# A change to a kernel

A Trainium2 kernel in raw Bass. Each change is traced through the code before it is run; then its result is given, and at the end why.

## The inputs

The reference program's inputs, by name, type and shape:

~~~text
x: float32 [8, 256, 512]
ctx_2048: float32 [8, 256, 512]
L0_xattn_Wh: float32 [4, 128, 128]
L0_xattn_wg_w: float32 [512, 512]
L0_xattn_wo_w: float32 [512, 512]
L0_xattn_gn_gamma: float32 [512]
L0_xattn_gn_beta: float32 [512]
L0_ffn_w1: float32 [1408, 512]
L0_ffn_w2: float32 [512, 1408]
L0_ffn_w3: float32 [1408, 512]
L1_xattn_Wi: float32 [1536, 16]
L1_xattn_bi: float32 [16]
L1_xattn_Wf: float32 [1536, 16]
L1_xattn_bf: float32 [16]
L1_xattn_ln_scale: float32 [512]
L1_ffn_norm_w: float32 [512]
L1_ffn_gate_w: float32 [32, 512]
L1_ffn_w13: float32 [32, 512, 512]
L1_ffn_w2: float32 [32, 256, 512]
L1_ffn_shared_gate_w: float32 [512, 256]
L1_ffn_shared_up_w: float32 [512, 256]
L1_ffn_shared_down_w: float32 [256, 512]
~~~

## The kernel

This version passes the check below. Parts that the changes do not touch are left out, as marked.

~~~python
from contextlib import ExitStack, contextmanager
import numpy as np
import concourse.bass as bass
from concourse import mybir
ALU = mybir.AluOpType
ACT = mybir.ActivationFunctionType
AX = mybir.AxisListType
F32 = mybir.dt.float32
BF16 = mybir.dt.bfloat16
I32 = mybir.dt.int32
U32 = mybir.dt.uint32
ds = bass.ds
P = 128
B, S, D = 8, 256, 512
KD = D // P
CB = S // P
T = B * S
NT = T // P
# ... lines 19 to 32 left out
NE, TOPK, FI = 32, 4, 256
CAP = 2 * T * TOPK // NE
RT = CAP // P
KI = FI // P
ROUTES = NE * RT
class Steps:
    def __init__(self, eng, sem):
        self.eng, self.sem, self.n, self.base = eng, sem, 0, 0
    def did(self, ins):
        ins.then_inc(self.sem, 1)
        self.n += 1
    def settle(self):
        self.eng.wait_ge(self.sem, self.base + self.n)
    def then(self, ins):
        self.did(ins)
        self.settle()
    @contextmanager
    def loop(self, lo, hi, per):
        before = self.n
        with self.eng.Fori(lo, hi) as i:
            self.base, self.n = (i - lo) * per + before, 0
            yield i
            assert self.n == per, f"{self.sem}: {self.n} steps in a round"
        self.base, self.n = 0, before + (hi - lo) * per
def shape_constants():
# ... lines 58 to 67 left out
    ident = np.eye(P, dtype=np.float32)
    future = np.where(r[:, None] <= r[None, :], 0.0, MASKED).astype(np.float32)
    before = (r[:, None] < r[None, :]).astype(np.float32)
# ... lines 71 to 76 left out
def program(nc, a, out, upto=99):
    with ExitStack() as top:
        held = [ExitStack(), []]
        def sem(name):
            held[1].append(held[0].enter_context(nc.semaphore(name)))
            return held[1][-1]
# ... lines 83 to 85 left out
                def _(pool):
                    nums = sorted(s.num for s in held[1])
                    runs = [n for n in nums if n - 1 not in nums]
                    for lo in runs:
                        hi = next(n for n in range(lo, 257) if n not in nums)
                        pool.sem_clear(range(lo, hi))
            held[0].close()
            held[:] = [ExitStack(), []]
        def scratch_dram(name, shape, dt=F32):
            return nc.dram_tensor(name, shape, dt, kind="Internal").ap()
        def psum(st, name, shape, dt=F32):
            return st.enter_context(nc.psum_tensor(name, shape, dt))
        def sbuf(st, name, shape, dt=F32):
            return st.enter_context(nc.sbuf_tensor(name, shape, dt))
        x = sbuf(top, "x_res", [P, NT, D])
        ident = sbuf(top, "ident", [P, P])
        powers = sbuf(top, "powers", [P, 2])
        x_rows = a["x"].rearrange("b (c p) d -> p (b c) d", p=P)
        ctx_rows = a["ctx_2048"].rearrange("b (c p) d -> p (b c) d", p=P)
        with ExitStack() as st:
            tern = {n: sbuf(st, f"tern_{n}", [P, KF * D], BF16) for n in ("w1", "w3", "w2")}
            w_mean = sbuf(st, "w_mean", [P, 3])
            raw = sbuf(st, "raw", [P, KF * D])
            with ExitStack() as sr:
                retention(nc, sr, sem, sbuf, psum, a, x, x_rows, ctx_rows, ident, powers, tern, w_mean, raw, upto)
            if upto >= 2:
                bit_ffn(nc, st, sem, sbuf, psum, x, ident, powers, tern, w_mean)
        clear_semaphores()
        if upto >= 3:
            with ExitStack() as st:
                mlstm(nc, st, sem, sbuf, psum, scratch_dram, a, x, ctx_rows, ident, powers, upto)
        if upto >= 4:
            with ExitStack() as st:
                experts(nc, st, sem, sbuf, psum, scratch_dram, a, x, ident, powers, out)
        else:
            dumped = sem("dumped")
            with nc.Block() as block:
                @block.sync
                def _(sp):
                    sp.dma_start(out.rearrange("b (c p) d -> p (b c) d", p=P), x[:]).then_inc(dumped, 16)
                    sp.wait_ge(dumped, 16)
        held[0].close()
class Norm:
# ... lines 129 to 136 left out
    def stats(self, steps, sources, eps):
# ... lines 138 to 144 left out
        self.nc.vector.tensor_scalar(self.ve[:, 0:len(sources)], self.mv[:, 0:len(sources), 1], eps, None,
                                     ALU.add).then_inc(self.var_ready, 1)
    def power(self, pool, powers, n, lanes):
        pool.wait_ge(self.var_ready, n)
        self.nc.gpsimd.tensor_tensor(self.rstd[:, 0:lanes], self.ve[:, 0:lanes],
                                     powers[:, 0:1].to_broadcast([P, lanes]), ALU.pow).then_inc(self.rstd_ready, 1)
def retention(nc, st, sem, sbuf, psum, a, x, x_rows, ctx_rows, ident, powers, tern, w_mean, raw, upto):
# ... lines 152 to 162 left out
    def load_raw(eng, j):
        src = a[f"L0_ffn_{names[j]}"].rearrange("(j p) d -> p j d", p=P)
        eng.dma_start(raw[:].rearrange("p (j d) -> p j d", j=src.shape[1]), src).then_inc(raw_in, 16)
    def abs_sum(act, j):
        act.wait_ge(raw_in, 16 * (j + 1))
        nc.scalar.activation(tern[names[j]][:], raw[:], ACT.Abs, accum_out=rsum[:, j:j + 1]).then_inc(abs_done, 1)
# ... lines 169 to 177 left out
    with ExitStack() as sa:
# ... lines 179 to 187 left out
        xt = sbuf(sa, "xt", [P, KD, S])
# ... lines 189 to 195 left out
        fill_done, dve_step = sem("fill_done"), sem("r_dve_step")
        setup_ps, setup_sb = sem("setup_ps"), sem("setup_sb")
        xn_ready, xt_ps, ct_ps, xt_sb, ct_sb = (sem(n) for n in ("xn_ready", "xt_ps", "ct_ps", "xt_sb", "ct_sb"))
        q_ps, v_ps, w_ps, q_sb, v_sb, w_sb = (sem(n) for n in ("q_ps", "v_ps", "w_ps", "q_sb", "v_sb", "w_sb"))
        scored, a_ready, ctx_used = sem("scored"), sem("a_ready"), sem("ctx_used")
        block = sa.enter_context(nc.Block())
        @block.sync
        def _(sp):
            sp.dma_start(x[:, 0:CB, :], x_rows[:, 0:CB, :]).then_inc(x_in[0], 16)
            sp.dma_start(ident[:], a["consts"][:, C_ID:C_ID + P]).then_inc(ident_in, 16)
# ... lines 206 to 220 left out
        def _(pool):
            steps = Steps(pool, pool_step)
            nc.gpsimd.memset(zeros[:], 0.0).then_inc(fill_done, 1)
            nc.gpsimd.memset(powers[:, 0:1], -0.5).then_inc(fill_done, 1)
            nc.gpsimd.memset(powers[:, 1:2], -1.0).then_inc(fill_done, 1)
            nc.gpsimd.memset(ones[:], 1.0).then_inc(fill_done, 1)
            pool.wait_ge(fill_done, 4)
            norm.power(pool, powers, 1, CB)
            with pool.Fori(0, B - 1) as b:
                norm.power(pool, powers, b + 2, CB)
            ternary(pool, steps, 0)
# ... lines 232 to 289 left out
        def _(pe):
# ... lines 291 to 304 left out
            def turn(dst, src, done):
                for k in range(KD):
                    last = nc.tensor.transpose(dst[:, k * P:(k + 1) * P], src[:, k * P:(k + 1) * P], ident[:])
                last.then_inc(done, 1)
# ... lines 309 to 354 left out
    with ExitStack() as sb_:
# ... lines 356 to 364 left out
        wo_in, dve_step = sem("wo_in"), sem("gn_dve_step")
        o_ps, y_ready, y_ps, y_scaled, z_ready, p_ps, x_added = (
            sem(n) for n in ("o_ps", "y_ready", "y_ps", "y_scaled", "z_ready", "p_ps", "x_added"))
        block = sb_.enter_context(nc.Block())
        @block.sync
        def _(sp):
            sp.dma_start(wo[:], a["L0_xattn_wo_w"].rearrange("(k p) n -> p k n", p=P)).then_inc(wo_in, 16)
            sp.dma_start(gam[:], a["L0_xattn_gn_gamma"].rearrange("(k p) -> p k", p=P),
                         allow_slow_non_contiguous=True).then_inc(wo_in, 16)
            sp.dma_start(bet[:], a["L0_xattn_gn_beta"].rearrange("(k p) -> p k", p=P),
                         allow_slow_non_contiguous=True).then_inc(wo_in, 16)
            load_raw(sp, 1)
            sp.wait_ge(pool_step, 2 * ROUND_STEPS)
            load_raw(sp, 2)
        @block.gpsimd
        def _(pool):
            steps = Steps(pool, pool_step)
            steps.n = ROUND_STEPS
            norm.power(pool, powers, 1, CB)
            norm.power(pool, powers, 2, CB)
            ternary(pool, steps, 1)
            with pool.Fori(2, B) as b:
                norm.power(pool, powers, b + 1, CB)
            ternary(pool, steps, 2)
# ... lines 389 to 441 left out
        def _(dve):
            steps = Steps(dve, dve_step)
            def normalise(b):
# ... lines 445 to 447 left out
                for c in range(CB):
                    nc.vector.tensor_scalar(y[:, c, :], o_bank[c][:], norm.mv[:, c, 0:1], norm.rstd[:, c:c + 1],
                                            ALU.subtract, ALU.mult).then_inc(y_ready, 1)
            def gate(b):
                for c in range(CB):
                    dve.wait_ge(y_scaled, 2 * b + c + 1)
                    z = zt[:, c, :].rearrange("p (k n) -> p k n", n=P)
                    nc.vector.tensor_tensor(z, z, wt[:, :, ds(S * b + c * P, P)], ALU.mult).then_inc(z_ready, 1)
            def residual(b):
                for c in range(CB):
                    dve.wait_ge(p_ps, 2 * b + c + 1)
                    nc.vector.tensor_tensor(x[:, ds(CB * b + c, 1), :], x[:, ds(CB * b + c, 1), :], p_bank[c][:],
                                            ALU.add).then_inc(x_added, 1)
            normalise(0)
            with steps.loop(0, B - 1, 4) as b:
                gate(b)
                normalise(b + 1)
                residual(b)
            gate(B - 1)
            residual(B - 1)
def bit_ffn(nc, st, sem, sbuf, psum, x, ident, powers, tern, w_mean):
    w1t = sbuf(st, "w1t", [P, KD, F0], BF16)
    w3t = sbuf(st, "w3t", [P, KD, F0], BF16)
    w2t = sbuf(st, "w2t", [P, KF, D], BF16)
    identb = sbuf(st, "identb", [P, P], BF16)
    xn = sbuf(st, "f_xn", [P, D])
    big = sbuf(st, "f_big", [P, 1])
    deq = sbuf(st, "f_deq", [P, 2])
# ... lines 476 to 494 left out
    dve_step, act_step = sem("f_dve_step"), sem("f_act_step")
# ... lines 496 to 502 left out
    for src, dst in (("w1", w1t), ("w3", w3t)):
        for k in range(KD):
            for j0 in range(0, KF, KA):
                n = min(KA, KF - j0)
                jobs.append(([tern[src][:, (j0 + j) * D + k * P:(j0 + j) * D + (k + 1) * P] for j in range(n)],
                             dst[:, k, j0 * P:(j0 + n) * P].rearrange("p (j n) -> p j n", n=P)))
    for f0 in range(0, KF, 2):
        n = min(2, KF - f0)
        jobs.append(([tern["w2"][:, m * F0 + (f0 + j) * P:m * F0 + (f0 + j + 1) * P] for j in range(n) for m in range(KD)],
                     w2t[:, f0:f0 + n, :].rearrange("p f (m n) -> p (f m) n", n=P)))
    block = st.enter_context(nc.Block())
    @block.gpsimd
    def _(pool):
        norm.power(pool, powers, 1, 1)
        with pool.Fori(1, NT) as t:
            norm.power(pool, powers, t + 1, 1)
    @block.tensor
    def _(pe):
        pe.wait_ge(idb_ready, 1)
        for n, (pieces, _) in enumerate(jobs):
# ... lines 523 to 534 left out
        def up(t, first=False):
            pe.wait_ge(xqt_sb, t + 1)
            for bank, wgt, done, freed in ((g_bank, w1t, g_ps, sil_ready), (u_bank, w3t, u_ps, u_used)):
                if not first:
                    pe.wait_ge(freed, t)
                for n in range(3):
                    lo, hi = 512 * n, min(512 * n + 512, F0)
                    for k in range(KD):
                        last = nc.tensor.matmul(bank[:, n, 0:hi - lo], xqt[:, k, :], wgt[:, k, lo:hi],
                                                start=k == 0, stop=k == KD - 1)
                last.then_inc(done, 1)
        def down(t):
            pe.wait_ge(hq_ready, t + 1)
            for k in range(KF):
                last = nc.tensor.transpose(tab[:, k, :] if k < KA else tbb[:, k - KA, :], hq[:, k * P:(k + 1) * P], identb[:])
                if k == KA - 1:
                    last.then_inc(hta_ps, 1)
            last.then_inc(htb_ps, 1)
            pe.wait_ge(hta_sb, t + 1)
            pe.wait_ge(htb_sb, t + 1)
            for k in range(KF):
                last = nc.tensor.matmul(ta[:], hqt[:, k, :], w2t[:, k, :], start=k == 0, stop=k == KF - 1)
            last.then_inc(o_ps, 1)
        turn_x(0)
        up(0, first=True)
# ... lines 560 to 573 left out
    def _(act):
        for n, (pieces, dst) in enumerate(jobs):
            if n % 2:
                act.wait_ge(wt_ps, n + 1)
                nc.scalar.copy(dst, (tab, tbb)[n % 2][:, 0:len(pieces), :]).then_inc(wt_sb[n % 2], 1)
        def copy_x(t):
            act.wait_ge(xqt_ps, t + 1)
            nc.scalar.copy(xqt[:], tbb[:, 0:KD, :]).then_inc(xqt_sb, 1)
# ... lines 582 to 587 left out
        def copy_h(t):
            act.wait_ge(hta_ps, t + 1)
            nc.scalar.copy(hqt[:, 0:KA, :], tab[:, 0:KA, :]).then_inc(hta_sb, 1)
            act.wait_ge(htb_ps, t + 1)
            nc.scalar.copy(hqt[:, KA:KF, :], tbb[:, 0:KF - KA, :]).then_inc(htb_sb, 1)
# ... lines 593 to 605 left out
    def _(dve):
        steps = Steps(dve, dve_step)
        nc.vector.tensor_copy(identb[:], ident[:]).then_inc(idb_ready, 1)
# ... lines 609 to 660 left out
def mlstm(nc, st, sem, sbuf, psum, scratch_dram, a, x, ctx_rows, ident, powers, upto):
# ... lines 662 to 669 left out
    with ExitStack() as sa:
# ... lines 671 to 681 left out
        stored = [sem(f"m_stored{u}") for u in range(2)]
        dve_step, xn_ready, xt_ps, ct_ps, xt_sb, ct_sb, g_ps, g_sb = (
            sem("m_" + n) for n in ("dve_step", "xn_ready", "xt_ps", "ct_ps", "xt_sb", "ct_sb", "g_ps", "g_sb"))
        block = sa.enter_context(nc.Block())
        @block.sync
        def _(sp):
# ... lines 688 to 695 left out
            def store(b, u):
                sp.wait_ge(xt_sb, 2 * b + 2)
                sp.dma_start(qt_d[ds(b, 1)].rearrange("b p n -> p (b n)"),
                             qt[:, u].rearrange("p k n -> p (k n)")).then_inc(stored[u], 16)
                sp.wait_ge(ct_sb, 2 * b + 2)
                sp.dma_start(kt_d[ds(b, 1)].rearrange("b p n -> p (b n)"),
                             kt[:, u].rearrange("p k n -> p (k n)")).then_inc(stored[u], 16)
                sp.wait_ge(g_sb, b + 1)
                for k in range(2):
                    sp.dma_start(gate_d[k, ds(b, 1)].rearrange("b h s -> (b h) s"),
                                 gts[k * NH:(k + 1) * NH, u, :]).then_inc(stored[u], 16)
# ... lines 707 to 716 left out
        def _(pool):
            with pool.Fori(0, B) as b:
                norm.power(pool, powers, b + 1, CB)
# ... lines 720 to 800 left out
    with ExitStack() as sg:
# ... lines 802 to 804 left out
        i_in, soft_ready, fl_in, dve_step, act_step, g_ready, fl_ready, t_ps, t_sb, negm_ready, negm_out = (
            sem("d_" + n) for n in ("i_in", "soft_ready", "fl_in", "dve_step", "act_step", "g_ready", "fl_ready",
                                    "t_ps", "t_sb", "negm_ready", "negm_out"))
        block = sg.enter_context(nc.Block())
        @block.sync
        def _(sp):
            sp.dma_start(fg[:], gate_d[1].rearrange("b h s -> (b h) s")).then_inc(i_in, 16)
            sp.dma_start(ig[:], gate_d[0].rearrange("b h s -> (b h) s")).then_inc(i_in, 16)
            sp.wait_ge(negm_ready, 1)
            sp.dma_start(negm_d, negm[:]).then_inc(negm_out, 16)
            sp.wait_ge(negm_out, 16)
        @block.scalar
        def _(act):
            steps = Steps(act, act_step)
            act.wait_ge(i_in, 32)
            steps.then(nc.scalar.activation(soft[:], fg[:], ACT.Abs))
            steps.then(nc.scalar.activation(soft[:], soft[:], ACT.Exp, scale=-1.0))
            nc.scalar.activation(soft[:], soft[:], ACT.Ln, bias=1.0).then_inc(soft_ready, 1)
            act.wait_ge(fl_in, 1)
            nc.scalar.activation(fl[:], fl[:], ACT.Exp, scale=-1.0).then_inc(fl_ready, 1)
# ... lines 825 to 840 left out
        def _(pe):
            for n, (src, ready) in enumerate(((g, g_ready), (fl, fl_ready))):
                pe.wait_ge(ready, 1)
                for c in range(CB):
                    last = nc.tensor.transpose(tg[:, (2 * n + c) * P:(2 * n + c + 1) * P], src[:, c * P:(c + 1) * P], ident[:])
                last.then_inc(t_ps, 1)
    GR = 2 * NG
    with ExitStack() as sh:
# ... lines 849 to 867 left out
        cst_in = sem("h_cst_in")
# ... lines 869 to 874 left out
        block = sh.enter_context(nc.Block())
# ... lines 876 to 901 left out
        def _(pool):
# ... lines 903 to 930 left out
            pool.sem_inc(x_added, OPEN_X)
# ... lines 932 to 938 left out
        def _(act):
# ... lines 940 to 948 left out
            def take(i, k):
# ... lines 950 to 953 left out
                nc.scalar.copy(hr[:, u, :, HG * g4:HG * (g4 + 1), :], pvb[par][:]).then_inc(h_sb, 1)
# ... lines 955 to 957 left out
            act.sem_inc(d_ready, OPEN_D)
            act.sem_inc(h_sb, OPEN_H)
# ... lines 960 to 971 left out
        def _(pe):
# ... lines 973 to 992 left out
            pe.sem_inc(pv_ps, OPEN_PV)
# ... lines 994 to 1002 left out
        def _(dve):
            steps = Steps(dve, dve_step)
            dve.wait_ge(cst_in, 32)
            def weigh(i, k):
# ... lines 1007 to 1010 left out
                nc.vector.scalar_tensor_tensor(cm[:, par], qk[:, :, 0:3 * P], float(DH) ** -0.5,
                                               dm[:, par].rearrange("p j c n -> p j (c n)"),
                                               ALU.mult, ALU.mult).then_inc(c_ready, 1)
            def divide(b, u, i):
# ... lines 1015 to 1020 left out
                nc.vector.tensor_tensor(hb[:], hr[:, u, :, :, 0:DH], nrm[:].unsqueeze(3).to_broadcast([P, CB, NH, DH]),
                                        ALU.mult).then_inc(h_read, 1)
                dve.wait_ge(h_read, OPEN_R + b + 1)
                steps.then(nc.vector.tensor_reduce(mu[:], hb[:], AX.X, ALU.add))
                nc.vector.tensor_scalar(mu[:], mu[:], 1.0 / DH, None, ALU.mult).then_inc(hc_in, 1)
            def variance(b):
                dve.wait_ge(sq_ready, b + 1)
                steps.then(nc.vector.tensor_reduce(var[:], sq[:], AX.X, ALU.add))
                nc.vector.tensor_scalar(var[:], var[:], 1.0 / DH, M_EPS, ALU.mult, ALU.add).then_inc(var_ready, 1)
            dve.sem_inc(c_ready, OPEN_C)
            dve.sem_inc(h_read, OPEN_R)
            with steps.loop(0, B // 2, 12) as i:
                for k in range(GR):
                    weigh(i, k)
                    if k == NG + 1:
                        divide(2 * i, 0, i)
                    if k == NG + 3:
                        variance(2 * i)
                divide(2 * i + 1, 1, i)
                variance(2 * i + 1)
def experts(nc, st, sem, sbuf, psum, scratch_dram, a, x, ident, powers, out):
    r_d = scratch_dram("r_d", [T, D])
    eo_d = scratch_dram("eo_d", [NE * CAP, D])
    logits = sbuf(st, "logits", [P, NT, NE])
# ... lines 1045 to 1050 stand in the diff
    w13_in = [sem(f"w13_in{u}") for u in range(2)]
    w2_in = [sem(f"w2_in{u}") for u in range(2)]
    def load_w13(eng, e, u):
        eng.dma_start(w13[:, u], a["L1_ffn_w13"][ds(e, 1)].rearrange("e (k p) f -> p (e k) f", p=P)).then_inc(w13_in[u], 16)
    def load_w2(eng, e, u):
        eng.dma_start(w2[:, u], a["L1_ffn_w2"][ds(e, 1)].rearrange("e (k p) f -> p (e k) f", p=P)).then_inc(w2_in[u], 16)
    with ExitStack() as sa:
        nw = sbuf(sa, "norm_w", [P, D])
        gw = sbuf(sa, "gate_w", [NE, D])
        gwt = sbuf(sa, "gate_wt", [P, KD, NE])
        sg = sbuf(sa, "sh_gate", [P, KD, FI])
# ... lines 1062 to 1071 left out
        av = sbuf(sa, "e_av", [P, KI, S])
# ... lines 1073 to 1078 left out
        (e_in, w_in, gwt_ps, gwt_sb, dve_step, xl_ready, base_ready, ms_ready, me_ready, rr_ready, r_ready, r_free,
         r_ps, rt_sb, l_ps, l_sb, g_ps, u_ps, sil_ready, av_ready, d_ps, added) = (
            sem("e_" + n) for n in ("in", "w_in", "gwt_ps", "gwt_sb", "dve_step", "xl_ready", "base_ready", "ms_ready",
# ... lines 1082 to 1085 left out
        block = sa.enter_context(nc.Block())
        @block.sync
        def _(sp):
# ... lines 1089 to 1097 left out
            sp.sem_inc(r_free, OPEN)
            with sp.Fori(0, B // 2) as i:
                for u in range(2):
                    b = 2 * i + u
                    sp.wait_ge(r_ready, b + 1)
                    sp.dma_start(r_d[ds(S * b, S), :].rearrange("(c p) d -> p c d", p=P), r[:, u]).then_inc(r_out[u], 16)
                    sp.wait_ge(r_out[u], 16 * i + 16)
                    sp.sem_inc(r_free, 1)
        @block.gpsimd
        def _(pool):
            pool.sem_inc(base_ready, OPEN)
            with pool.Fori(0, B) as b:
                norm.power(pool, powers, b + 1, CB)
                pool.wait_ge(me_ready, b + 1)
                nc.gpsimd.tensor_tensor(rr[:], me[:], powers[:, 0:1].to_broadcast([P, CB]), ALU.pow).then_inc(rr_ready, 1)
                pool.wait_ge(xl_ready, b + 1)
                xb = x[:, ds(CB * b, CB), :]
                nc.gpsimd.tensor_tensor(xb, xb, xl[:], ALU.add).then_inc(base_ready, 1)
        @block.vector
        def _(dve):
            steps = Steps(dve, dve_step)
            dve.sem_inc(av_ready, OPEN)
            dve.wait_ge(gwt_ps, 1)
            nc.vector.tensor_copy(gwt[:], lbank[:, 0:KD * NE].rearrange("p (k n) -> p k n", n=NE)).then_inc(gwt_sb, 1)
            dve.wait_ge(e_in, 32)
            def prepare(b, u):
# ... lines 1124 to 1131 left out
                nc.vector.tensor_scalar(me[:], ms[:], 1.0 / D, M_EPS, ALU.mult, ALU.add).then_inc(me_ready, 1)
# ... lines 1133 to 1138 left out
            def finish(b):
                dve.wait_ge(l_ps, b + 1)
                nc.vector.tensor_copy(logits[:, ds(CB * b, CB), :],
                                      lbank[:, 0:CB * NE].rearrange("p (c n) -> p c n", n=NE)).then_inc(l_sb, 1)
# ... lines 1143 to 1145 left out
                nc.vector.tensor_tensor(av[:], gsil[:], ubank[:], ALU.mult).then_inc(av_ready, 1)
# ... lines 1147 to 1153 left out
            dve.sem_inc(added, 1)
            dve.sem_inc(l_sb, 1)
# ... lines 1156 to 1163 left out
        def _(act):
# ... lines 1165 to 1169 left out
            def silu(b):
# ... lines 1171 to 1175 left out
                act.wait_ge(av_ready, OPEN + b)
                nc.scalar.activation(gsil[:], gbank[:], ACT.Silu).then_inc(sil_ready, 1)
# ... lines 1178 to 1183 left out
        def _(pe):
# ... lines 1185 to 1188 left out
            pe.sem_inc(r_ps, OPEN)
            pe.sem_inc(d_ps, OPEN)
            pe.wait_ge(gwt_sb, 1)
            pe.wait_ge(w_in, 48)
            def batch(b, u):
# ... lines 1194 to 1211 left out
                pe.wait_ge(av_ready, OPEN + b + 1)
# ... lines 1213 to 1221 left out
    with ExitStack() as sr:
# ... lines 1223 to 1234 left out
        offs = sbuf(sr, "rt_offs", [P, NT, NE])
        pos = sbuf(sr, "rt_pos", [P, NT, NE])
        prod = sbuf(sr, "rt_prod", [P, TOPK, NT, NE])
        pk = sbuf(sr, "rt_pk", [P, NT, TOPK])
        pi = sbuf(sr, "rt_pi", [P, NT, TOPK], I32)
        li = sbuf(sr, "rt_li", [P, NT, TOPK], I32)
        bi = sbuf(sr, "rt_bi", [P, NT, TOPK], I32)
        lo = sbuf(sr, "rt_lo", [P, NT * TOPK])
        hi = sbuf(sr, "rt_hi", [P, NT * TOPK])
        inb = sbuf(sr, "rt_inb", [P, NT * TOPK])
        sf = sbuf(sr, "rt_sf", [P, NT * TOPK])
        ohlo = sbuf(sr, "rt_ohlo", [P, 2, TOPK, P])
        ohhi = sbuf(sr, "rt_ohhi", [P, 2, TOPK, P])
# ... lines 1248 to 1257 stand in the diff
        def _(sp):
            sp.dma_start(cst[:], a["consts"][:, C_BEF:C_ALL]).then_inc(cst_in, 16)
        @block.gpsimd
        def _(pool):
            nc.gpsimd.memset(onesb[:], 1.0).then_inc(fills, 1)
            nc.gpsimd.memset(zerob[:], 0.0).then_inc(fills, 1)
        @block.scalar
        def _(act):
            act.wait_ge(ex_in, 1)
            nc.scalar.activation(ex[:], ex[:], ACT.Exp).then_inc(ex_ready, 1)
        @block.tensor
        def _(pe):
            pe.sem_inc(hot_used, 2)
            pe.wait_ge(fills, 2)
            nc.tensor.matmul(tab[:], zerob[:], zerob[:], start=True, stop=False, skip_group_check=True)
# ... lines 1273 to 1278 stand in the diff
                    for k in range(TOPK):
                        last = nc.tensor.matmul(tab[:], ohlo[:, u, k, :], ohhi[:, u, k, :], start=False, stop=False,
                                                skip_group_check=True)
                    last.then_inc(hot_used, 1)
        @block.vector
        def _(dve):
            steps = Steps(dve, dve_step)
            dve.wait_ge(cst_in, 16)
            nc.vector.tensor_copy(beforeb[:], bef).then_inc(mask_ready, 1)
            for t in range(NT):
                steps.did(nc.vector.max(m8[:, t, :], logits[:, t, :]))
# ... lines 1290 to 1292 left out
            nc.vector.tensor_tensor(ex[:], m8[:, :, 0:TOPK], m8[:, :, 0:1].to_broadcast([P, NT, TOPK]),
                                    ALU.subtract).then_inc(ex_in, 1)
            steps.settle()
            steps.then(nc.vector.tensor_copy(ef[:], i8[:, :, 0:TOPK]))
            for k in range(TOPK):
                steps.did(nc.vector.tensor_tensor(oh[:, k], iota[:, 0:NE].unsqueeze(1).to_broadcast([P, NT, NE]),
                                                  ef[:, :, k:k + 1].to_broadcast([P, NT, NE]), ALU.is_equal))
            steps.settle()
            steps.then(nc.vector.tensor_tensor(mask[:], oh[:, 0], oh[:, 1], ALU.add))
            steps.then(nc.vector.tensor_tensor(mask[:], mask[:], oh[:, 2], ALU.add))
            nc.vector.tensor_tensor(maskb[:].rearrange("p (t n) -> p t n", n=NE), mask[:], oh[:, 3], ALU.add).then_inc(mask_ready, 1)
            steps.then(nc.vector.memset(offs[:, 0, :], 0.0))
            dve.wait_ge(ex_ready, 1)
            steps.then(nc.vector.tensor_reduce(es[:], ex[:], AX.X, ALU.add))
            steps.then(nc.vector.reciprocal(es[:], es[:]))
            steps.did(nc.vector.tensor_tensor(wk[:], ex[:], es[:].unsqueeze(2).to_broadcast([P, NT, TOPK]), ALU.mult))
# ... lines 1309 to 1314 stand in the diff
            steps.settle()
            for k in range(TOPK):
                steps.did(nc.vector.tensor_reduce(pk[:, :, k], prod[:, k], AX.X, ALU.add))
            steps.settle()
            flat = lambda v: v[:].rearrange("p t k -> p (t k)")
            steps.did(nc.vector.tensor_copy(pi[:], pk[:]))
            steps.did(nc.vector.tensor_scalar(sf[:], flat(pk), float(CAP - 1), None, ALU.min))
            steps.then(nc.vector.tensor_scalar(inb[:], flat(pk), float(CAP), None, ALU.is_lt))
            steps.did(nc.vector.tensor_scalar(li[:], pi[:], P - 1, None, ALU.bitwise_and))
            steps.then(nc.vector.tensor_scalar(bi[:], pi[:], P.bit_length() - 1, None, ALU.arith_shift_right))
# ... lines 1325 to 1327 left out
            steps.then(nc.vector.scalar_tensor_tensor(hi[:], flat(ef), float(RT), hi[:], ALU.mult, ALU.add))
            steps.then(nc.vector.scalar_tensor_tensor(hi[:], hi[:], 1.0, inb[:], ALU.add, ALU.mult))
            steps.then(nc.vector.tensor_scalar(hi[:], hi[:], -1.0, None, ALU.add))
            with dve.Fori(0, NT // 2) as i:
                for u in range(2):
                    t = 2 * i + u
                    dve.wait_ge(hot_used, t + 1)
                    for k in range(TOPK):
                        c = ds(TOPK * t + k, 1)
                        nc.vector.tensor_scalar(ohlo[:, u, k, :], iota, lo[:, c], None, ALU.is_equal)
# ... lines 1338 to 1499 stand in the diff
        y = sbuf(sc, "c_y", [P, 2, D])
        got = [sem(f"c_got{u}") for u in range(2)]
        y_out = [sem(f"c_out{u}") for u in range(2)]
        sx_ready, dve_step, y_ready, y_free = (sem("c_" + n) for n in ("sx_ready", "dve_step", "y_ready", "y_free"))
        out_rows = out.rearrange("b (c p) d -> p (b c) d", p=P)
        block = sc.enter_context(nc.Block())
        @block.gpsimd
        def _(pool):
            with pool.Fori(0, NT // 2) as i:
                for u in range(2):
                    t = 2 * i + u
                    pool.wait_ge(y_ready, t + 1)
                    nc.gpsimd.tensor_copy(sx[u][:], slot[:, ds(TOPK * t, TOPK)]).then_inc(sx_ready, 1)
                    pool.wait_ge(sx_ready, t + 1)
                    nc.gpsimd.tensor_tensor(carry[:, u:u + 1], powers[:, 0:1], powers[:, 0:1], ALU.mult)
                    for k in range(TOPK):
                        nc.gpsimd.indirect_dma_start(
                            out=rows[u][:, k, :], out_offset=None, in_=eo_d,
                            in_offset=bass.IndirectOffsetOnAxis(ap=sx[u][:, k:k + 1], axis=0),
                            bounds_check=NE * CAP - 1, oob_is_err=False).then_inc(got[u], 16)
        @block.vector
        def _(dve):
            steps = Steps(dve, dve_step)
            dve.sem_inc(y_ready, 2)
            with steps.loop(0, NT // 2, 2 * (TOPK - 1)) as i:
                for u in range(2):
                    t = 2 * i + u
                    dve.wait_ge(got[u], 16 * TOPK * (i + 1))
                    dve.wait_ge(y_free, t + 1)
                    for k in range(TOPK):
                        ins = nc.vector.scalar_tensor_tensor(
# ... lines 1531 to 1537 left out
        def _(sp):
            sp.sem_inc(y_free, 2)
            with sp.Fori(0, NT // 2) as i:
                for u in range(2):
                    t = 2 * i + u
                    sp.wait_ge(y_ready, 2 + t + 1)
                    sp.dma_start(out_rows[:, ds(t, 1), :].rearrange("p o d -> p (o d)"), y[:, u]).then_inc(y_out[u], 16)
                    sp.wait_ge(y_out[u], 16 * i + 16)
                    sp.sem_inc(y_free, 1)
# ... lines 1547 to 1562 left out
~~~

## The check

Each version is built for the chip and then run in the instruction-level simulator with its race detector on. The run must end, and the outputs must be finite and agree with the reference within bounds. A version can fail by a data race, a semaphore race, a deadlock, NaN or inf, wrong values, a read of memory that it has not written, or a refusal by the build. The simulator fills memory that was never written with NaN and refuses most reads of bytes that still belong to an earlier tile.

## Change 1, to the kernel above

~~~diff
--- before.py
+++ after.py
@@ -1045,6 +1045,9 @@
     route = sbuf(st, "route", [P, ROUTES], I32)
     slot = sbuf(st, "slot", [P, NT * TOPK], I32)
     wk = sbuf(st, "wk", [P, NT, TOPK])
+    unit_tile = sbuf(st, "unit_tile", [P, ROUTES + 2], I32)
+    unit_ends = sbuf(st, "unit_ends", [P, NE], I32)
+    rounds = sbuf(st, "rounds", [P, 1], I32)
     carry = sbuf(st, "carry", [P, 2])
     w13 = sbuf(st, "w13", [P, 2, KD, 2 * FI])
     w2 = sbuf(st, "w2", [P, 2, KI, D])
@@ -1248,10 +1251,19 @@
         rank_bank = psum(sr, "rt_rank", [P, 512])
         cnt_bank = psum(sr, "rt_cnt", [P, 512])
         tab = psum(sr, "rt_tab", [P, P])
+        tile_bank = psum(sr, "rt_tile", [P, P])
+        tiles = sbuf(sr, "rt_tiles", [P, NE])
+        tiles_i = sbuf(sr, "rt_tiles_i", [P, NE], I32)
+        ends = sbuf(sr, "rt_ends", [P, NE])
+        past = sbuf(sr, "rt_past", [P, NE])
+        unit = sbuf(sr, "rt_unit", [P, 1])
+        utile = sbuf(sr, "rt_utile", [P, 1])
+        utile_w = sbuf(sr, "rt_utile_w", [P, P])
+        fill = sbuf(sr, "rt_fill", [P, 2])
         bef, iota, tok = cst[:, 0:P], cst[:, P:2 * P], cst[:, 2 * P:2 * P + NT]
-        cst_in, dve_step, step2, ex_in, ex_ready, mask_ready, ranked, hot_ready, hot_used, tab_ps = (
+        cst_in, dve_step, step2, ex_in, ex_ready, mask_ready, ranked, hot_ready, hot_used, tile_ps = (
             sem("rt_" + n) for n in ("cst_in", "dve_step", "step2", "ex_in", "ex_ready", "mask_ready", "ranked",
-                                     "hot_ready", "hot_used", "tab_ps"))
+                                     "hot_ready", "hot_used", "tile_ps"))
         fills = sem("rt_fills")
         block = sr.enter_context(nc.Block())
         @block.sync
@@ -1273,6 +1285,8 @@
             pe.wait_ge(mask_ready, 2)
             nc.tensor.matmul(rank_bank[:], beforeb[:], maskb[:], start=True, stop=True)
             nc.tensor.matmul(cnt_bank[:], onesb[:], maskb[:], start=True, stop=True).then_inc(ranked, 1)
+            pe.wait_ge(mask_ready, 3)
+            nc.tensor.matmul(tile_bank[:], utile_w[:], ident[:], start=True, stop=True).then_inc(tile_ps, 1)
             with pe.Fori(0, NT // 2) as i:
                 for u in range(2):
                     pe.wait_ge(hot_ready, 2 * i + u + 1)
@@ -1309,6 +1323,23 @@
             dve.wait_ge(ranked, 1)
             for t in range(NT - 1):
                 steps.then(nc.vector.tensor_tensor(offs[:, t + 1, :], offs[:, t, :], cnt_bank[:, t * NE:(t + 1) * NE], ALU.add))
+            steps.then(nc.vector.tensor_tensor(tiles[:], offs[:, NT - 1, :], cnt_bank[:, (NT - 1) * NE:NT * NE], ALU.add))
+            steps.then(nc.vector.tensor_scalar(tiles[:], tiles[:], float(CAP), float(P - 1), ALU.min, ALU.add))
+            steps.then(nc.vector.tensor_copy(tiles_i[:], tiles[:]))
+            steps.then(nc.vector.tensor_scalar(tiles_i[:], tiles_i[:], P.bit_length() - 1, None, ALU.arith_shift_right))
+            steps.then(nc.vector.tensor_copy(tiles[:], tiles_i[:]))
+            steps.did(nc.vector.tensor_scalar(unit[:], tok[:, 0:1], float(T), None, ALU.add))
+            steps.then(nc.vector.tensor_tensor_scan(ends[:], tiles[:], tiles[:], 0.0, ALU.add, ALU.bypass))
+            steps.did(nc.vector.tensor_copy(unit_ends[:], ends[:]))
+            steps.did(nc.vector.tensor_scalar(past[:], ends[:], unit[:], None, ALU.is_le))
+            steps.then(nc.vector.tensor_scalar(tiles[:], tiles[:], -1.0, float(RT), ALU.mult, ALU.add))
+            steps.did(nc.vector.tensor_scalar(rounds[:], unit_ends[:, NE - 1:NE], 1, None, ALU.add))
+            steps.then(nc.vector.tensor_tensor(past[:], past[:], tiles[:], ALU.mult))
+            steps.did(nc.vector.tensor_scalar(rounds[:], rounds[:], 1, None, ALU.arith_shift_right))
+            steps.then(nc.vector.tensor_reduce(utile[:], past[:], AX.X, ALU.add))
+            steps.then(nc.vector.tensor_scalar(utile[:], utile[:], unit[:], float(ROUTES - 1), ALU.add, ALU.min))
+            nc.vector.tensor_copy(utile_w[:], utile[:].to_broadcast([P, P])).then_inc(mask_ready, 1)
+            steps.did(nc.vector.memset(fill[:], float(ROUTES - 1)))
             steps.then(nc.vector.tensor_tensor(pos[:], offs[:], rank_bank[:].rearrange("p (t n) -> p t n", n=NE), ALU.add))
             for k in range(TOPK):
                 steps.did(nc.vector.tensor_tensor(prod[:, k], oh[:, k], pos[:], ALU.mult))
@@ -1338,162 +1369,137 @@
                         last = nc.vector.tensor_scalar(ohhi[:, u, k, :], iota, hi[:, c], tok[:, ds(t, 1)],
                                                        ALU.is_equal, ALU.mult)
                     last.then_inc(hot_ready, 1)
+            dve.wait_ge(tile_ps, 1)
+            steps.did(nc.vector.tensor_copy(unit_tile[:, 0:ROUTES], tile_bank[:]))
+            steps.did(nc.vector.tensor_copy(unit_tile[:, ROUTES:], fill[:]))
             dve.wait_ge(hot_used, 2 + NT)
             steps.then(nc.vector.tensor_scalar(route[:], tab[:], float(T), None, ALU.add))
     with ExitStack() as se:
-        ix = [sbuf(se, f"x_ix{u}", [P, RT], I32) for u in range(2)]
-        xg = [sbuf(se, f"x_g{u}", [P, RT, D]) for u in range(2)]
-        xt = sbuf(se, "x_t", [P, KD, CAP])
-        gs = sbuf(se, "x_gs", [P, KI, CAP])
-        av = sbuf(se, "x_av", [P, KI, CAP])
-        eo = sbuf(se, "x_eo", [P, 2, RT, D])
-        abank = [psum(se, f"x_a{j}", [P, CAP]) for j in range(4)]
-        bbank = [psum(se, f"x_b{j}", [P, CAP]) for j in range(4)]
-        got = [sem(f"x_got{u}") for u in range(2)]
-        eo_out = [sem(f"x_out{u}") for u in range(2)]
-        (fills, ix_ready, xt_ps, xt_a, xt_d, gu_ps, gs_ready, av_ready, eo_ps, eo_a, eo_d_, eo_free) = (
-            sem("x_" + n) for n in ("fills", "ix_ready", "xt_ps", "xt_a", "xt_d", "gu_ps", "gs_ready", "av_ready",
-                                    "eo_ps", "eo_a", "eo_d", "eo_free"))
-        O2, O4, O8 = 2, 4, 8
+        ix = [sbuf(se, f"x_ix{s}", [P, 1], I32) for s in range(2)]
+        xg = [sbuf(se, f"x_g{s}", [P, D]) for s in range(2)]
+        xt = [sbuf(se, f"x_t{s}", [P, KD, P]) for s in range(2)]
+        gs = [sbuf(se, f"x_gs{s}", [P, FI]) for s in range(2)]
+        av = [sbuf(se, f"x_av{s}", [P, FI]) for s in range(2)]
+        avt = [sbuf(se, f"x_avt{s}", [P, KI, P]) for s in range(2)]
+        eo = [sbuf(se, f"x_eo{s}", [P, D]) for s in range(2)]
+        xbank = [psum(se, f"x_xb{s}", [P, D]) for s in range(2)]
+        hbank = [psum(se, f"x_h{s}", [P, 2 * FI]) for s in range(2)]
+        abank = [psum(se, f"x_ab{s}", [P, FI]) for s in range(2)]
+        obank = [psum(se, f"x_o{s}", [P, D]) for s in range(2)]
+        got = [sem(f"x_got{s}") for s in range(2)]
+        eo_out = [sem(f"x_out{s}") for s in range(2)]
+        fills, ix_ready, w_ready, xt_ps, xt_sb, h_ps, gs_ready, av_ready, at_ps, at_sb, eo_ps, eo_sb = (
+            sem("x_" + n) for n in ("fills", "ix_ready", "w_ready", "xt_ps", "xt_sb", "h_ps", "gs_ready", "av_ready",
+                                    "at_ps", "at_sb", "eo_ps", "eo_sb"))
         block = se.enter_context(nc.Block())
+        def count(eng):
+            return eng.value_load(rounds[0:1, 0:1], min_val=1, max_val=ROUTES // 2)
+        def tile_of(eng, j):
+            return eng.value_load(unit_tile[0:1, ds(j, 1)], min_val=0, max_val=ROUTES - 1)
         @block.gpsimd
         def _(pool):
-            for u in range(2):
-                nc.gpsimd.memset(xg[u][:], 0.0).then_inc(fills, 1)
+            for s in range(2):
+                nc.gpsimd.memset(xg[s][:], 0.0).then_inc(fills, 1)
             pool.wait_ge(fills, 2)
-            with pool.Fori(0, NE // 2) as i:
-                for u in range(2):
-                    e = 2 * i + u
-                    pool.wait_ge(xt_ps, O8 + 4 * (e - 2) + 4)
-                    nc.gpsimd.tensor_copy(ix[u][:], route[:, ds(RT * e, RT)]).then_inc(ix_ready, 1)
-                    pool.wait_ge(ix_ready, e + 1)
-                    nc.gpsimd.tensor_tensor(carry[:, u:u + 1], powers[:, 0:1], powers[:, 0:1], ALU.mult)
-                    for q in range(RT):
-                        nc.gpsimd.indirect_dma_start(
-                            out=xg[u][:, q, :], out_offset=None, in_=r_d,
-                            in_offset=bass.IndirectOffsetOnAxis(ap=ix[u][:, q:q + 1], axis=0),
-                            bounds_check=T - 1, oob_is_err=False).then_inc(got[u], 16)
+            n = count(pool)
+            with pool.Fori(0, n + 1) as i:
+                for s in range(2):
+                    j = 2 * i + s
+                    nc.gpsimd.tensor_copy(ix[s][:], route[:, ds(tile_of(pool, j), 1)]).then_inc(ix_ready, 1)
+                    pool.wait_ge(ix_ready, j + 1)
+                    pool.wait_ge(xt_ps, j)
+                    nc.gpsimd.tensor_tensor(carry[:, s:s + 1], powers[:, 0:1], powers[:, 0:1], ALU.mult)
+                    nc.gpsimd.indirect_dma_start(
+                        out=xg[s][:], out_offset=None, in_=r_d,
+                        in_offset=bass.IndirectOffsetOnAxis(ap=ix[s][:], axis=0),
+                        bounds_check=T - 1, oob_is_err=False).then_inc(got[s], 16)
         @block.sync
         def _(sp):
-            sp.sem_inc(eo_free, O2)
-            def store(i, u):
-                e = 2 * i + u
-                sp.wait_ge(eo_a, O2 + 2 * e + 2)
-                sp.wait_ge(eo_d_, O2 + 2 * e + 2)
-                sp.dma_start(eo_d[ds(CAP * e, CAP), :].rearrange("(q p) d -> p q d", p=P), eo[:, u]).then_inc(eo_out[u], 16)
-            def stored(i, u):
-                sp.wait_ge(eo_out[u], 16 * i + 16)
-                sp.sem_inc(eo_free, 1)
+            def arrived(i, u):
+                sp.wait_ge(w13_in[u], 16 * i + 16)
+                sp.wait_ge(w2_in[u], 16 * i + 16)
+                sp.sem_inc(w_ready, 1)
             with sp.Fori(0, NE // 2 - 1) as i:
                 for u in range(2):
                     e = 2 * i + u
-                    sp.wait_ge(gu_ps, 4 * e + 4)
+                    arrived(i, u)
+                    sp.wait_ge(eo_ps, sp.value_load(unit_ends[0:1, ds(e, 1)], min_val=0, max_val=ROUTES))
                     load_w13(sp, e + 2, u)
-                    sp.wait_ge(eo_ps, O4 + 4 * e + 4)
                     load_w2(sp, e + 2, u)
-                    store(i, u)
-                    stored(i, u)
-            for u in range(2):
-                store(NE // 2 - 1, u)
-                stored(NE // 2 - 1, u)
+            arrived(NE // 2 - 1, 0)
+            arrived(NE // 2 - 1, 1)
         @block.tensor
         def _(pe):
-            def turn(i, u):
-                pe.wait_ge(got[u], 16 * RT * (i + 1))
+            def turn(i, s):
+                pe.wait_ge(got[s], 16 * i + 16)
                 for k in range(KD):
-                    for q in range(RT):
-                        last = nc.tensor.transpose(abank[k][:, q * P:(q + 1) * P], xg[u][:, q, k * P:(k + 1) * P], ident[:])
-                    last.then_inc(xt_ps, 1)
-            def up(i, u):
-                e = 2 * i + u
-                pe.wait_ge(w13_in[u], 16 * i + 16)
-                pe.wait_ge(xt_a, 2 * e + 2)
-                pe.wait_ge(xt_d, 2 * e + 2)
-                for j in range(4):
-                    f = (j % 2) * KI + j // 2
-                    pe.wait_ge((eo_a, eo_d_)[j % 2], O2 + 2 * e - 2 + j // 2 + 1)
-                    for k in range(KD):
-                        last = nc.tensor.matmul(bbank[j][:], w13[:, u, k, f * P:(f + 1) * P], xt[:, k, :],
-                                                start=k == 0, stop=k == KD - 1)
-                    last.then_inc(gu_ps, 1)
-            def down(i, u):
-                e = 2 * i + u
-                pe.wait_ge(w2_in[u], 16 * i + 16)
-                pe.wait_ge(av_ready, O2 + 2 * e + 2)
-                for q in range(RT):
-                    for f in range(KI):
-                        last = nc.tensor.matmul(bbank[q][:], av[:, f, q * P:(q + 1) * P], w2[:, u, f, :],
-                                                start=f == 0, stop=f == KI - 1)
-                    last.then_inc(eo_ps, 1)
-            pe.sem_inc(xt_ps, O8)
-            pe.sem_inc(eo_ps, O4)
+                    last = nc.tensor.transpose(xbank[s][:, k * P:(k + 1) * P], xg[s][:, k * P:(k + 1) * P], ident[:])
+                last.then_inc(xt_ps, 1)
+            def up(i, s):
+                e = tile_of(pe, 2 * i + s) // RT
+                pe.wait_ge(w_ready, e + 1)
+                pe.wait_ge(xt_sb, 2 * i + s + 1)
+                for k in range(KD):
+                    last = nc.tensor.matmul(hbank[s][:], xt[s][:, k, :], w13[:, ds(e % 2, 1), k, :],
+                                            start=k == 0, stop=k == KD - 1)
+                last.then_inc(h_ps, 1)
+                return e % 2
+            def turn_act(i, s):
+                pe.wait_ge(av_ready, 2 * i + s + 1)
+                for f in range(KI):
+                    last = nc.tensor.transpose(abank[s][:, f * P:(f + 1) * P], av[s][:, f * P:(f + 1) * P], ident[:])
+                last.then_inc(at_ps, 1)
+            def down(i, s, half):
+                pe.wait_ge(at_sb, 2 * i + s + 1)
+                pe.wait_ge(eo_sb, 2 * i + s)
+                for f in range(KI):
+                    last = nc.tensor.matmul(obank[s][:], avt[s][:, f, :], w2[:, ds(half, 1), f, :],
+                                            start=f == 0, stop=f == KI - 1)
+                last.then_inc(eo_ps, 1)
             pe.wait_ge(fills, 2)
             turn(0, 0)
-            with pe.Fori(0, NE // 2 - 1) as i:
-                up(i, 0)
-                turn(i, 1)
-                down(i, 0)
-                up(i, 1)
-                turn(i + 1, 0)
-                down(i, 1)
-            i = NE // 2 - 1
-            up(i, 0)
-            turn(i, 1)
-            down(i, 0)
-            up(i, 1)
-            down(i, 1)
+            turn(0, 1)
+            n = count(pe)
+            with pe.Fori(0, n) as i:
+                half = [up(i, 0), up(i, 1)]
+                for s in range(2):
+                    turn_act(i, s)
+                    turn(i + 1, s)
+                    down(i, s, half[s])
         @block.scalar
         def _(act):
-            def turned(e):
-                for n in range(2):
-                    act.wait_ge(xt_ps, O8 + 4 * e + 2 * n + 1)
-                    nc.scalar.copy(xt[:, 2 * n, :], abank[2 * n][:]).then_inc(xt_a, 1)
-            def expert(i, u, final=False):
-                e = 2 * i + u
-                for f in range(KI):
-                    act.wait_ge(gu_ps, 4 * e + 2 * f + 1)
-                    act.wait_ge(av_ready, 2 * e + f + 1)
-                    nc.scalar.activation(gs[:, f, :], bbank[2 * f][:], ACT.Silu).then_inc(gs_ready, 1)
-                if not final:
-                    turned(e + 1)
-                act.wait_ge(eo_free, e + 1)
-                for n in range(2):
-                    act.wait_ge(eo_ps, O4 + 4 * e + 2 * n + 1)
-                    nc.scalar.copy(eo[:, u, 2 * n, :], bbank[2 * n][:]).then_inc(eo_a, 1)
-            act.sem_inc(eo_a, O2)
-            turned(0)
-            with act.Fori(0, NE // 2 - 1) as i:
-                expert(i, 0)
-                expert(i, 1)
-            expert(NE // 2 - 1, 0)
-            expert(NE // 2 - 1, 1, final=True)
+            def turned(i, s):
+                act.wait_ge(xt_ps, 2 * i + s + 1)
+                nc.scalar.copy(xt[s][:], xbank[s][:].rearrange("p (k n) -> p k n", n=P)).then_inc(xt_sb, 1)
+            turned(0, 0)
+            turned(0, 1)
+            n = count(act)
+            with act.Fori(0, n) as i:
+                for s in range(2):
+                    act.wait_ge(h_ps, 2 * i + s + 1)
+                    act.wait_ge(av_ready, 2 * i + s)
+                    nc.scalar.activation(gs[s][:], hbank[s][:, 0:FI], ACT.Silu).then_inc(gs_ready, 1)
+                for s in range(2):
+                    turned(i + 1, s)
+                    act.wait_ge(eo_ps, 2 * i + s + 1)
+                    act.wait_ge(eo_out[s], 16 * i)
+                    nc.scalar.copy(eo[s][:], obank[s][:]).then_inc(eo_sb, 1)
+                    act.wait_ge(eo_sb, 2 * i + s + 1)
+                    act.dma_start(eo_d[ds(P * tile_of(act, 2 * i + s), P), :], eo[s][:]).then_inc(eo_out[s], 16)
+            for s in range(2):
+                act.wait_ge(eo_out[s], 16 * n)
         @block.vector
         def _(dve):
-            def turned(e):
-                for n in range(2):
-                    dve.wait_ge(xt_ps, O8 + 4 * e + 2 * n + 2)
-                    nc.vector.tensor_copy(xt[:, 2 * n + 1, :], abank[2 * n + 1][:]).then_inc(xt_d, 1)
-            def expert(i, u, final=False):
-                e = 2 * i + u
-                for f in range(KI):
-                    dve.wait_ge(gu_ps, 4 * e + 2 * f + 2)
-                    dve.wait_ge(gs_ready, 2 * e + f + 1)
-                    dve.wait_ge(eo_ps, O4 + 4 * e)
-                    nc.vector.tensor_tensor(av[:, f, :], gs[:, f, :], bbank[2 * f + 1][:], ALU.mult).then_inc(av_ready, 1)
-                if not final:
-                    turned(e + 1)
-                dve.wait_ge(eo_free, e + 1)
-                for n in range(2):
-                    dve.wait_ge(eo_ps, O4 + 4 * e + 2 * n + 2)
-                    nc.vector.tensor_copy(eo[:, u, 2 * n + 1, :], bbank[2 * n + 1][:]).then_inc(eo_d_, 1)
-            dve.sem_inc(eo_d_, O2)
-            dve.sem_inc(av_ready, O2)
-            turned(0)
-            with dve.Fori(0, NE // 2 - 1) as i:
-                expert(i, 0)
-                expert(i, 1)
-            expert(NE // 2 - 1, 0)
-            expert(NE // 2 - 1, 1, final=True)
+            n = count(dve)
+            with dve.Fori(0, n) as i:
+                for s in range(2):
+                    dve.wait_ge(gs_ready, 2 * i + s + 1)
+                    dve.wait_ge(at_ps, 2 * i + s)
+                    nc.vector.tensor_tensor(av[s][:], gs[s][:], hbank[s][:, FI:2 * FI], ALU.mult).then_inc(av_ready, 1)
+                for s in range(2):
+                    dve.wait_ge(at_ps, 2 * i + s + 1)
+                    dve.wait_ge(eo_ps, 2 * i + s)
+                    nc.vector.tensor_copy(avt[s][:], abank[s][:].rearrange("p (f n) -> p f n", n=P)).then_inc(at_sb, 1)
     with ExitStack() as sc:
         sx = [sbuf(sc, f"c_sx{u}", [P, TOPK], I32) for u in range(2)]
         rows = [sbuf(sc, f"c_rows{u}", [P, TOPK, D]) for u in range(2)]
~~~

### Trace

1. Hunks in order.
 - Hunk 1: adds `unit_tile` [P,130] I32, `unit_ends` [P,32] I32, `rounds` [P,1] I32.
 - Hunk 2: adds PSUM `tile_bank` [P,128], small SBUF tiles (`tiles`, `ends`, `past`, `unit`, `utile_w`, `fill` and others), and renames semaphore `tab_ps` to `tile_ps`.
 - Hunk 3: PE waits `mask_ready` 3 and runs one matmul into `tile_bank`.
 - Hunk 4: a DVE chain builds `unit_ends`, `rounds`, `utile_w`, `fill`.
 - Hunk 5: `unit_tile` is filled; the expert loop is rewritten from 32 fixed experts to `rounds` rounds of two 128-row units. It has new buffers per `s`, 8 PSUM tensors, 12 shared semaphores plus `got` and `eo_out`, and addresses taken from `value_load`.

2. Constants. T = 2048, NE = 32, TOPK = 4, so CAP = 512, RT = 4, ROUTES = 128, KI = 2, KD = 4. The new chain sets `tiles` = (min(count, 512) + 127) >> 7, at most 4. The scan gives inclusive prefix sums `ends`. With 8192 routes the total is at most 64 + 32 = 96, so `rounds` = (total + 1) >> 1 is at most 48, under `max_val=ROUTES // 2` = 64.

3. Is the tile formula right? `past` is `ends <= unit`, and the sum of RT − tiles over past experts, plus unit, is 4e + (unit − ends[e−1]). That is the right tile if `unit` is p; the contents of `tok` are in omitted lines, though `route = tab + T` fits a token index minus T. Units past the total clamp to 127. For `ends` = 2, 5, ..., unit 2 gives 1·4 − 2 + 2 = 4, the first tile of expert 1. The arithmetic closes.

4. Are the DVE neighbours ordered? `unit` is `did`, then the scan is `then`, which settles both. `unit_ends` and `past` are settled by the `tiles` rewrite's `then`; `rounds` is settled at the `past` multiply before its shift. `utile` settles before `utile_w`. `fill` settles with the `pos` instruction. The final `route` `then` settles `rounds` and `unit_tile` before the block ends. A wait stands before each dependent read, which is what the Trainium skill's VectorE page requires for a same-engine read-after-write.

5. `tile_bank`: `utile_w.T @ ident` gives utile[j] in column j on every row. DVE waits `tile_ps` before reading. Could it share a bank with `tab`, also [P,128]? Its `start=True` would then clear the bits of `tab`, since the Trainium skill's PSUM page says a first matmul clears the whole 2 KiB bank. Whether `psum_tensor` rounds to a bank is not shown, so this stays open and carries little weight.

6. Gathers. For unit j, Pool copies `ix[s]`, then waits `pool.wait_ge(xt_ps, j)`. Gather 0 waits 0; gather 1 waits for turn 0; gather 2 waits for turns 0 and 1, so `xg[0]` is free. `ix[0]` at j = 2 is rewritten after the j = 1 wait for `xt_ps` 1, hence after gather 0 landed. Last trip: j = 2n + 1 reads `unit_tile` column at most 97 of 130. PE turns number 2 + 2n, equal to the gathers. This closes.

7. Activation chain. ACT writes `gs[s]` after `av_ready` ≥ 2i + s, so the previous reader is done. DVE writes `av[s]` after `at_ps` ≥ 2i + s and `avt[s]` after `eo_ps` ≥ 2i + s. `up` overwrites `hbank[s]` after both readers: PE has waited on `av_ready` for that unit in the earlier round, and `av_ready` follows `gs_ready`. `obank[s]` is overwritten after `eo_sb` ≥ 2i + s. `xbank[s]` at `turn(i+1, s)` follows `up`'s wait on `xt_sb` for 2i + s + 1. These close.

8. Output stores. ACT waits `eo_out[s]` ≥ 16i before rewriting `eo[s]`, and waits `eo_sb` before the DMA. Do two stores hit one tile? Only with an odd total, where the padding unit goes to tile 127, and only if expert 31 fills four tiles would the preceding unit share it. That is a data-dependent possibility of unordered DRAM writes, not a certainty.

9. Weights. SP runs `arrived(i, u)`, which increments `w_ready`, then
 `sp.wait_ge(eo_ps, sp.value_load(unit_ends[0:1, ds(e, 1)], ...))`, then loads expert e + 2.
 No other line increments `w_ready`. Trip e = 0: `w_ready` = 1, then SP stalls until `eo_ps` ≥ ends[0]. Only after that does it reach `arrived(0, 1)`, which makes `w_ready` = 2. Expert 1's weights may have landed long before; the announcement still sits behind the wait.

10. PE in a round runs `half = [up(i, 0), up(i, 1)]` first, then for each s `turn_act`, `turn`, `down`. `up` contains `pe.wait_ge(w_ready, e + 1)`, and `eo_ps` is incremented only by `down`. Question: can `up(i, 1)` need a `w_ready` that depends on `down(i, 0)`?
 - ends[0] = 2: round 0 has units 0 and 1, both expert 0, needing `w_ready` 1. Both `down`s run, `eo_ps` = 2, SP passes, `w_ready` = 2. Round 1 may begin.
 - ends[0] = 3: round 1 has unit 2 (expert 0) and unit 3 (expert 1). `up(1, 0)` passes with `w_ready` = 1. `up(1, 1)` waits for 2. SP waits `eo_ps` ≥ 3, while `eo_ps` is 2, and the third increment is in `down(1, 0)`, behind `up(1, 1)` in PE program order. Neither moves.
 - Generally, a boundary with ends[e] odd and e ≤ 29 closes the cycle whenever the next unit belongs to a later expert. A later empty expert does not remove the wait on ends[e].
 - Last trips: SP's loop ends at e = 29; experts 30 and 31 are announced by the two closing `arrived` calls with no wait between them, so only the boundary after expert 30 is free.

11. Is an odd ends[e] among the first 30 met? The mean load is 8192 / 32 = 256 rows, exactly at the edge between 2 and 3 tiles. Expert counts scatter around this under ordinary routing, so tile counts mix 2 and 3 and prefix sums turn odd soon. All 30 prefix sums being even would require every one of those experts to use an even tile count. The routing inputs are not visible, but that is very unlikely.

12. Does anything else release SP or PE? ACT and DVE do not increment `eo_ps` or `w_ready`. Pool waits on `xt_ps`, and `turn(i+1, s)` also sits behind `up(i, 1)`. ACT is in `turned(i+1, 0)`, waiting on the same PE. No escape exists.

13. Remaining legality: the matmul moving operand `w13[:, ds(e % 2, 1), k, :]` has 512 columns against `hbank` [P,512], one bank; `w2` likewise. The eight expert PSUM tensors fit eight banks even if the 1 KiB `abank`s are padded. GpSimd touches only SBUF. The race options in steps 5 and 8 depend on unseen allocation or on unusual data.

14. Weighing: the SP/PE cycle of steps 9 and 10 follows from program order alone once a prefix sum is odd, and it would occur in an early round, before any store race at the tail. The open bank question of step 5 ranks second. The forecast is that the run stops with PE waiting on `w_ready` and SP on `eo_ps`.

Verdict before the run: it deadlocks (chance of passing: 4 in 100).

### Result

The version deadlocked.

~~~text
DeadlockException: Deadlock detected!
simulate(): machine quiescent with 6 timeline(s) still parked — deadlock:
  Core 0: PE waits for SP, SP waits for PE.
  The program has branches, so an instruction said to be still to come may never run.
  Core 0: PE is stuck at I-4313 (RegisterAlu, just before kernel.py:1443): x_w_ready (Sem162) is 1 and must be >= 2. SP I-4146 (EventSemaphore, just before kernel.py:1426) adds 1 on each pass of its loop, and SP is stuck in that loop at I-4916; 3 more instructions would add to it.
  Core 0: SP is stuck at I-4916 (FusedRegOps, just before kernel.py:1057): x_eo_ps (Sem154) is 2 and must be >= 3. PE I-4374 (Matmult, kernel.py:1456) adds 1 on each pass of its loop, and PE is stuck in that loop at I-4313; 1 more instruction would add to it.
  Core 0: ACT is stuck at I-4431 (EventSemaphore, just before kernel.py:1481): x_h_ps (Sem159) is 3 and must be >= 4. PE I-4293 (Matmult, kernel.py:1443) adds 1 on each pass of its loop, and PE is stuck in that loop at I-4313; 1 more instruction would add to it.
  Core 0: PL is stuck at I-4125 (TensorTensor, kernel.py:1411): x_xt_ps (Sem161) is 4 and must be >= 5. PE I-4358 (Matmult, kernel.py:1436) adds 1 on each pass of its loop, and PE is stuck in that loop at I-4313; 1 more instruction would add to it.
  Core 0: DVE is stuck at I-4527 (EventSemaphore, just before kernel.py:1498): x_gs_ready (Sem158) is 3 and must be >= 4. ACT I-4427 (Activation, kernel.py:1481) adds 1 on each pass of its loop, and ACT is stuck in that loop at I-4431; 1 more instruction would add to it.
~~~

## Trying a fix

Steps 9 and 10 found this, case ends[0] = 3: PE in `up(1, 1)` needs `x_w_ready` 2 and sees 1; SP needs `x_eo_ps` 3 and sees 2. Each unit's `down` must precede the next `up`. Announcing one expert earlier would still fail past an empty expert.

~~~diff
--- before.py
+++ after.py
@@ -1462,9 +1462,9 @@
             n = count(pe)
             with pe.Fori(0, n) as i:
-                half = [up(i, 0), up(i, 1)]
                 for s in range(2):
+                    half = up(i, s)
                     turn_act(i, s)
                     turn(i + 1, s)
-                    down(i, s, half[s])
+                    down(i, s, half)
         @block.scalar
         def _(act):
@@ -1480,5 +1480,4 @@
                     act.wait_ge(av_ready, 2 * i + s)
                     nc.scalar.activation(gs[s][:], hbank[s][:, 0:FI], ACT.Silu).then_inc(gs_ready, 1)
-                for s in range(2):
                     turned(i + 1, s)
                     act.wait_ge(eo_ps, 2 * i + s + 1)
@@ -1497,5 +1496,4 @@
                     dve.wait_ge(at_ps, 2 * i + s)
                     nc.vector.tensor_tensor(av[s][:], gs[s][:], hbank[s][:, FI:2 * FI], ALU.mult).then_inc(av_ready, 1)
-                for s in range(2):
                     dve.wait_ge(at_ps, 2 * i + s + 1)
                     dve.wait_ge(eo_ps, 2 * i + s)
~~~

Every `down` of earlier experts now precedes the `up` that needs the next `w_ready`, so SP can always advance, also past empty experts. ACT and DVE take the same unit order, since `down(i, 0)` otherwise waits through them for `up(i, 1)`. All counts per round stay. Overlap between a pair's units is reduced. What remains is anything the deadlock hid: the padding store to tile 127 or a wrong value. Both look unlikely. Chance of passing: 87 in 100.

The patched version passed the check.

The run confirms that the cycle is gone; the patched version was not run on a chip. The patch orders more than needed: pairs sharing an expert could still issue both `up`s first, so "must precede" overstates. "waits through them" fits only via DVE's old order: with DVE reordered, `down(i, 0)` needs nothing from the second Silu, so ACT's edit is unproven as necessary. Nothing printed shows whether the run met an empty expert.

## Why change 1 failed

The deciding rule is program order in the code: an engine reaches a signal only after every wait that stands before it. Announcing an expert may therefore wait only for work that PE can finish without that announcement.

Before the change PE had no `w_ready` to wait for. It waited for `w13_in[u]` and `w2_in[u]` directly, so landed weights needed no announcement by SP.

A chip would hang too (not run): the waits are unsatisfiable, a cause the Trainium skill's hang page lists.

The trace in hindsight. Steps 9 and 10 decided it.

Step 12 is false: "ACT is in `turned(i+1, 0)`". ACT is at the wait before the Silu, `act.wait_ge(h_ps, 2 * i + s + 1)` with i = 1, s = 1: `h_ps` is 3 and must be 4. The cycle is unaffected.

Step 11 guessed at the routing; the result shows an odd ends[0]. Step 3's reading of `tok` rested on left-out lines.

Steps 5 and 8 stay open as to the chip; the patched version leaves their lines as they were. In step 5, clearing the bits of `tab` would lose only zeros, since the hot matmuls come later. In step 8, both stores would carry the same tile's result in the routed rows.

To carry over. When fixed per-expert work becomes data-sized units paired per round, set each engine's order side by side at an odd boundary: a "weights ready" signal must not sit behind a wait for work that the consumer issues only after needing that signal. Check an empty expert as well.
